# A change to a kernel

A Trainium2 kernel in raw Bass. Each change is traced through the code before it is run; then its result is given, and at the end why.

## The inputs

From the reference program:

~~~python
kernel_name = 'mk_early_fusion_d1_tok_img1024_r4_90e978'
~~~

The reference program's inputs, by name, type and shape:

~~~text
x: float32 [64, 3, 96, 96]
txt: float32 [64, 128, 256]
L0_tok_cls_token: float32 [1, 1, 256]
L0_tok_cls_pos_embedding: float32 [1, 1, 256]
L0_tok_ln1_g: float32 [768]
L0_tok_ln1_b: float32 [768]
L0_tok_W: float32 [768, 256]
L0_tok_bias: float32 [256]
L0_tok_ln2_g: float32 [256]
L0_tok_ln2_b: float32 [256]
L0_attn_W_q: float32 [256, 256]
L0_attn_W_k: float32 [256, 256]
L0_attn_W_v: float32 [256, 256]
L0_attn_W_o: float32 [256, 256]
L0_attn_W_down_kv: float32 [256, 64]
L0_attn_W_up_k: float32 [64, 256]
L0_attn_W_up_v: float32 [64, 256]
L0_ffn_ln1_w: float32 [256]
L0_ffn_ln1_b: float32 [256]
L0_ffn_ln2_w: float32 [256]
L0_ffn_ln2_b: float32 [256]
L0_ffn_attn_gate_w: float32 [256, 8]
L0_ffn_q_w: float32 [8, 256, 128]
L0_ffn_q_b: float32 [8, 128]
L0_ffn_k_w: float32 [256, 128]
L0_ffn_k_b: float32 [128]
L0_ffn_v_w: float32 [256, 128]
L0_ffn_v_b: float32 [128]
L0_ffn_o_w: float32 [8, 128, 256]
L0_ffn_o_b: float32 [8, 256]
L0_ffn_rel_table: float32 [129, 128]
L0_ffn_ff_gate_w: float32 [256, 16]
L0_ffn_ff_w1: float32 [16, 256, 128]
L0_ffn_ff_b1: float32 [16, 128]
L0_ffn_ff_w2: float32 [16, 128, 256]
L0_ffn_ff_b2: float32 [16, 256]
~~~

## The kernel

This version passes the check below. Parts that the changes do not touch are left out, as marked.

~~~python
import concourse.bass as bass
from concourse import mybir
from concourse.alu_op_type import AluOpType as ALU
from contextlib import ExitStack
F32 = mybir.dt.float32
BF16 = mybir.dt.bfloat16
U32 = mybir.dt.uint32
ACT = mybir.ActivationFunctionType
AX = mybir.AxisListType
D = 256
HALF = D // 128
PATCH, CH, GRID = 16, 3, 6
NPATCH = GRID * GRID
TXT = 128
SEQ = 1 + NPATCH + TXT
PAIR = 2 * SEQ
TT = PAIR // 3
PF = CH * PATCH * PATCH
PC = PF // 128
HEADS, HD, GROUPS = 16, 16, 4
LAT = 64
EA, EF = 8, 16
MAXP = 64
REL = 2 * MAXP + 1
SIDE = SEQ - 1 - MAXP
REM = SEQ - 128
WIDE = 384
IMG1 = WIDE - SEQ
SPAN = 2 * SEQ - 1
EPS = 1e-5
ARENA = 26200
SLOTS = [(0, 0, 0, 128, 0), (1, 0, 128, 64, 0), (1, 64, 138, 64, 1), (2, 0, 202, 128, 1)]
HEAD_STEPS = HEADS + 4
EXPERT_STEPS = (3, 5, 7, 9, 11, 13, 14, 15, 16, 17, 18, 19)
FIRST_SCORES = 6
def spread(ap, n):
    return bass.AP(ap.tensor, ap.offset, [list(ap.ap[0]), [0, n], list(ap.ap[-1])])
def columns(ap, n):
    return bass.AP(ap.tensor, ap.offset, [list(x) for x in ap.ap] + [[0, n]])
def ends_of(ap):
    return bass.AP(ap.tensor, ap.offset + 128, [list(ap.ap[0]), [SEQ, 2], [-128, 2], [1, REM]])
def at(eng, value):
    return value if isinstance(value, int) else eng.to_reg(value)
def wait_all(eng, *pairs):
    found = [(sem, at(eng, value)) for sem, value in pairs]
    for sem, value in found:
        eng.wait_ge(sem, value)
def early_fusion(nc, t, out):
    images = t["x"].shape[0]
    pairs = images // 2
    PI = min(16, images)
    PR = PI * GRID
    patch_steps = images // PI
    SCALE_Q = 128.0 ** -0.5
    ctx = ExitStack()
    with ctx:
        def sb(name, shape, dt=F32):
            return ctx.enter_context(nc.sbuf_tensor(name, shape, dt))
        arena = sb("arena", [128, ARENA])
        ends = {"early": 0, "late": 0}
        def within(when, shape):
            size = 1
            for x in shape[1:]:
                size *= x
            at = ends[when]
            ends[when] = at + size
            assert ends[when] <= ARENA, ends
            v = arena[0:shape[0], at:at + size]
            names = ["a", "b", "c", "d"][:len(shape) - 1]
            if len(names) == 1:
                return v
            return v.rearrange(f"p ({' '.join(names)}) -> p {' '.join(names)}", **dict(zip(names, shape[1:])))
        def sem(name):
            return ctx.enter_context(nc.semaphore(name))
        banks = [ctx.enter_context(nc.psum_tensor(f"bank{b}", [128, 512], F32)) for b in range(8)]
        S_BANKS = banks[0:2]
        PT, CT, HB, GB = banks[2], banks[3], banks[4], banks[5]
        ACC = banks[6:8]
        tokens_dram = nc.dram_tensor("patch_tokens", [images * NPATCH, D], F32)
        cls_dram = nc.dram_tensor("cls_rows", [2, D], F32)
        span_dram = nc.dram_tensor("rel_span", [EA, 3 * 128, SPAN], F32)
# ... lines 82 to 99 left out
        maskc = sb("maskc", [2 * REM, 2])
# ... lines 101 to 110 left out
        vbm = sb("vbm", [2 * REM, 2, 128])
# ... lines 112 to 115 left out
        fgatew = sb("fgatew", [128, HALF, EF])
# ... lines 117 to 145 left out
        x2T = within("late", [128, HALF, PAIR])
# ... lines 147 to 166 left out
        vmr = within("late", [2 * REM, 2, 2, 128])
# ... lines 168 to 224 left out
        feat_ready = sem("feat_ready")
# ... lines 226 to 248 left out
        mk_done = sem("mk_done")
        mk_act = sem("mk_act")
        mk_dve = sem("mk_dve")
# ... lines 252 to 265 left out
        fg_done = sem("fg_done")
# ... lines 267 to 276 left out
        WLOADS = 0
        block = ctx.enter_context(nc.Block())
        XN, TRAN, FEAT = 2, 4, 4
        UNITS = HEADS + EA
        PROJ, PACT = 11, 11
        @block.sync
        def _(sp):
# ... lines 284 to 319 left out
            def spans(n):
                for e in range(EA):
                    sp.wait_ge(rel_ready, at(sp, n * EA + e + 1))
                    sp.dma_start(span_dram[e].rearrange("(s p) w -> p s w", p=128), spans_of[e % 4]).then_inc(span_out[e % 4], 16)
                    if e >= 1:
                        skew(n, e - 1)
                skew(n, EA - 1)
            def skew(n, e):
                r = at(sp, n * (EA // 4 * 16) + (e // 4 + 1) * 16)
                sp.wait_ge(span_out[e % 4], r)
                base = e * 3 * 128 * SPAN
                T = span_dram[:, :, :].tensor
                for slot, row, rows, q0 in ((0, 0, 128, 0), (2, 0, 128, REM), (1, 0, REM, 128), (1, 128 - REM, REM, 0)):
                    s = bass.AP(T, base + (slot * 128 + row) * SPAN + SEQ - 1 - q0, [[SPAN - 1, rows], [1, SEQ]])
                    sp.dma_start(bias[row:row + rows, e, slot, :], s).then_inc(bias_in[e], 16)
            def store(n):
                rows = out.rearrange("b s d -> (b s) d")
                r = at(sp, n * 1 + 1)
                sp.wait_ge(y_ready, r)
                sp.dma_start(rows[bass.ds(n * PAIR, PAIR), :].rearrange("(c p) d -> p c d", p=TT), resid[:, :, :]).then_inc(stored, 16)
# ... lines 340 to 352 left out
        def _(pool):
# ... lines 354 to 363 left out
            def inverse_root(var, rstd, k):
                pool.wait_ge(var, at(pool, k))
                nc.gpsimd.tensor_tensor(rs[:, :], ve[:, :], neghalf[0:TT, 0:3], ALU.pow).then_inc(rstd, 1)
            def pair(n, more):
                for g in range(GROUPS):
                    if g:
# ... lines 370 to 376 left out
                for k in range(HALF):
                    pool.wait_ge(feat_ready, at(pool, n * FEAT + 1 + k))
                    pool.sem_inc(pool_turn, 1)
                    nc.gpsimd.tensor_copy(x1R[:, k].rearrange("p a (b r) -> p a b r", b=2), ends_of(x1T[:, k, :])).then_inc(x1r_ready, 1)
# ... lines 381 to 389 left out
        def _(act):
            def load(dst, source):
                nonlocal WLOADS
                act.dma_start(dst, source, allow_slow_non_contiguous=True).then_inc(w_in, 16)
                WLOADS += 16
# ... lines 395 to 456 left out
            def features(n, k, dst, gain):
                for c in range(HALF):
                    act.wait_ge(xn_tran, at(act, n * TRAN + 2 * k + c + 1))
                    nc.scalar.activation(dst[:, c, :], S_BANKS[c][:, 0:PAIR], ACT.Identity,
                                         bias=lnw[:, gain + 1, c:c + 1], scale=lnw[:, gain, c:c + 1]).then_inc(feat_ready, 1)
            def early_features(p, c):
                act.wait_ge(axn_tran, at(act, p * 2 + c + 1))
                nc.scalar.copy(xaT[:, c, :], GB[:, 0:PAIR]).then_inc(afeat_ready, 1)
            def take_queries(p):
                for g in range(GROUPS):
                    act.wait_ge(proj_done, at(act, p * PROJ + g + 1))
                    nc.scalar.copy(qT[:, g, :], (CT, PT)[g % 2][:, 0:PAIR]).then_inc(proj_act, 1)
            def take_latent(p):
                act.wait_ge(proj_done, at(act, p * PROJ + 5))
                nc.scalar.copy(latT[:, :], CT[0:LAT, 0:PAIR]).then_inc(proj_act, 1)
                nc.scalar.copy(latR[:, :, :].rearrange("p a (b r) -> p a b r", b=2), ends_of(CT[0:LAT, 0:PAIR])).then_inc(proj_act, 1)
            def take_keys(p):
                for g in range(GROUPS):
                    act.wait_ge(proj_done, at(act, p * PROJ + 6 + g))
                    nc.scalar.copy(kT[:, g, :], (PT, CT)[g % 2][:, 0:PAIR]).then_inc(proj_act, 1)
            def take_values(p):
                act.wait_ge(proj_done, at(act, p * PROJ + 10))
                nc.scalar.copy(v_main[:, :, :, 0:HD].rearrange("p a h d -> p (a h) d"), PT[:, :].rearrange("p (h d) -> p h d", d=HD)).then_inc(proj_act, 1)
            def softmax_row(n, u, parity):
                act.wait_ge(max_ready, at(act, n * UNITS + u + 1))
                for s in range(3):
                    acc = sums[:, s, u:u + 1] if u < HEADS else msum[:, u - HEADS, s:s + 1]
                    last = nc.scalar.activation(prob[:, parity, s, u % 2 * SEQ:(u % 2 + 1) * SEQ], sc[:, u % 2, s, :], ACT.Exp,
                                                bias=nmax[:, u % 2, s:s + 1], scale=1.0, accum_out=acc)
                last.then_inc(prob_ready, 1)
            def take_main(n, u):
                p, h = divmod(u, 2)
                act.wait_ge(pt_done, at(act, n * (3 * UNITS // 2) + 3 * p + h + 1))
                nc.scalar.copy(ptm[:, u % 4, :], PT[:, 0:WIDE]).then_inc(pt_taken, 1)
            def take_rem(n, p):
                act.wait_ge(pt_done, at(act, n * (3 * UNITS // 2) + 3 * p + 3))
                nc.scalar.copy(ptr[:, p % 2, :], PT[0:2 * REM, 0:WIDE]).then_inc(pt_taken, 1)
            def relu(m, e):
                if e == 0:
                    act.wait_ge(up_done, at(act, m * EF + 1))
                else:
                    wait_all(act, (up_done, m * EF + e + 1), (gated_ready, m * EF + e))
                nc.scalar.activation(hr[:, :], HB[:, 0:PAIR], ACT.Relu, bias=b1[:, e:e + 1], scale=1.0).then_inc(relu_ready, 1)
            def top_exp_step(n, k):
                act.wait_ge(top_diff, at(act, n * 2 + k + 1))
                rows = 128 if k == 0 else TT
                nc.scalar.activation(ge[0:rows, :], gd[0:rows, :], ACT.Exp).then_inc(top_exp, 1)
            def gate_rows(m):
                act.wait_ge(fg_tran, at(act, m * 2 + 1))
                nc.scalar.copy(gatesT_f[:, :], HB[0:EF, 0:PAIR]).then_inc(fgT_ready, 1)
                act.wait_ge(fg_tran, at(act, m * 2 + 2))
                nc.scalar.copy(partsT[:, :], GB[0:3 * EF, 0:PAIR]).then_inc(fgT_ready, 1)
            def latent_attention(n, m):
                e = 0
                for h in range(HEAD_STEPS):
                    if h % 2 == 0 and h >= 4:
                        take_rem(n, (h - 4) // 2)
                    if h >= 6 and h % 4 == 2:
                        g = (h - 6) // 4
                        act.wait_ge(pv_done, at(act, n * (GROUPS + EA) + g + 1))
                        nc.scalar.copy(cts[:, :], CT[:, 0:PAIR]).then_inc(cts_ready, 1)
                    if 2 <= h < HEADS + 2:
                        take_main(n, h - 2)
                    if h == 2 and m is not None:
                        gate_rows(m)
                    if h < HEADS:
                        softmax_row(n, h, (h // 2) % 2)
                    if m is not None and h in EXPERT_STEPS:
                        relu(m, e)
                        e += 1
                if m is not None:
                    for e in range(len(EXPERT_STEPS), EF):
                        relu(m, e)
            def mixture_of_attention(n, more):
                features(n, 0, x1T, 0)
                act.wait_ge(mk_done, at(act, n * 4 + 1))
                nc.scalar.activation(kmT[:, :], HB[:, 0:PAIR], ACT.Identity, bias=kb[:, 0:1], scale=1.0).then_inc(mk_act, 1)
                top_exp_step(n, 0)
                for e in range(EA + 1):
                    if e < EA:
                        act.wait_ge(q_done, at(act, n * EA + e + 1))
                        nc.scalar.activation(qm[:, e, :], (HB, GB)[e % 2][:, 0:PAIR], ACT.Identity, bias=qbs[:, e:e + 1], scale=SCALE_Q).then_inc(q_ready, 1)
                    if e >= 1:
                        x = e - 1
                        if x >= 4:
                            wait_all(act, (rel_done, n * EA + x + 1), (span_out[x % 4], n * (EA // 4 * 16) + 16))
                        else:
                            act.wait_ge(rel_done, at(act, n * EA + x + 1))
                        nc.scalar.copy(spans_of[x % 4][:, :, SIDE:SIDE + REL],
                                       (CT, PT)[x % 2][:, 0:3 * REL].rearrange("p (s r) -> p s r", s=3)).then_inc(rel_mid, 1)
                    if e >= FIRST_SCORES + 1:
                        softmax_row(n, HEADS + e - FIRST_SCORES - 1, 0)
                wait_all(act, (span_out[0], n * (EA // 4 * 16) + 32), (span_out[1], n * (EA // 4 * 16) + 32))
                for x in range(2, EA + 5):
                    if x % 2 == 0 and 4 <= x < EA + 4:
                        take_rem(n, (HEADS + x - 4) // 2)
                    if 2 <= x < EA + 2:
                        take_main(n, HEADS + x - 2)
                    if x < EA:
                        softmax_row(n, HEADS + x, x // 2 % 2)
                    if 4 <= x < EA + 4:
                        e = x - 4
                        act.wait_ge(pv_done, at(act, n * (GROUPS + EA) + GROUPS + e + 1))
                        nc.scalar.copy(cm[:, e % 2, :], (CT, HB)[e % 2][:, 0:PAIR]).then_inc(cts_ready, 1)
                    if more and x in (6, 7):
                        early_features(n + 1, x - 6)
                if more:
                    take_queries(n + 1)
                features(n, 1, x2T, 2)
                if more:
                    take_latent(n + 1)
                top_exp_step(n, 1)
                if more:
                    take_keys(n + 1)
                    take_values(n + 1)
            early_features(0, 0)
            early_features(0, 1)
            take_queries(0)
            take_latent(0)
            take_keys(0)
            take_values(0)
            latent_attention(0, None)
            mixture_of_attention(0, True)
            with act.Fori(0, pairs - 2) as n:
                latent_attention(n + 1, n)
                mixture_of_attention(n + 1, True)
            latent_attention(pairs - 1, pairs - 2)
            mixture_of_attention(pairs - 1, False)
            gate_rows(pairs - 1)
            for e in range(EF):
                relu(pairs - 1, e)
        @block.vector
        def _(dve):
            count = [0]
            def link(i):
                count[0] += 1
                return i.then_inc(dve_step, 1)
            def linked():
                dve.wait_ge(dve_step, count[0])
            def restart():
                linked()
                dve.sem_clear(dve_step)
                count[0] = 0
            dve.wait_ge(w_in, WLOADS)
            nc.vector.tensor_tensor(clsr[:], clsr[:], clsp[:], ALU.add).then_inc(cls_sum, 1)
            link(nc.vector.tensor_tensor(peb[:], peb[:], spread(tln2b[0:PR, :], GRID), ALU.add))
            link(nc.vector.tensor_tensor(wk_v[:, 0], wk_v[:, 0], wk_v[:, 1], ALU.add))
            link(nc.vector.tensor_copy(pick[:], pick_f[:]))
            link(nc.vector.tensor_scalar(qbs[:], qb[:], SCALE_Q, None, ALU.mult))
            link(nc.vector.tensor_scalar(vbm[:, 0, :], vb[0:2 * REM, :], maskc[:, 0:1], None, ALU.mult))
            nc.vector.tensor_scalar(vbm[:, 1, :], vb[0:2 * REM, :], maskc[:, 1:2], None, ALU.mult).then_inc(setup_dve, 1)
            dve.wait_ge(setup_pe, 1)
            for k in range(HALF):
# ... lines 610 to 614 left out
            for step in range(patch_steps):
# ... lines 616 to 622 left out
                linked()
                nc.vector.tensor_scalar(pve[:, :], pmv[:, :, 1], EPS, None, ALU.add).then_inc(pvar, 1)
                dve.wait_ge(prstd, 2 * step + 1)
                def normalize(w):
                    u = step * GRID + w
                    if u >= 2:
                        dve.wait_ge(ptran, 2 * (u - 1))
                    i = nc.vector.tensor_scalar(xpn[:, u % 2, :].rearrange("r (q w) -> r q w", w=PATCH), xw[:, w],
                                                pmv[:, w, 0:1], prs[:, w:w + 1], ALU.subtract, ALU.mult)
                    i.then_inc(pnorm, 1)
                normalize(0)
# ... lines 634 to 636 left out
                for w in range(GRID):
                    u = step * GRID + w
                    dve.wait_ge(pmm, u + 1)
                    nc.vector.tensor_tensor(ytok[:, w, :], (CT, PT)[u % 2][0:PR, 0:D], tbias[0:PR, :], ALU.add).then_inc(padd, 1)
                    dve.wait_ge(padd, u + 1)
                    link(nc.vector.bn_stats(pst[:, w, 0, :], ytok[:, w, :]))
# ... lines 643 to 648 left out
                linked()
                nc.vector.tensor_scalar(pve[:, :], pmv[:, :, 1], EPS, None, ALU.add).then_inc(pvar, 1)
                dve.wait_ge(prstd, 2 * step + 2)
                for w in range(GRID):
                    link(nc.vector.tensor_scalar(ytok[:, w, :], ytok[:, w, :], pmv[:, w, 0:1], prs[:, w:w + 1], ALU.subtract, ALU.mult))
                linked()
                link(nc.vector.tensor_tensor(ytok[:], ytok[:], spread(ln2g[0:PR, :], GRID), ALU.mult))
                linked()
                nc.vector.tensor_tensor(ytok[:], ytok[:], peb[:], ALU.add).then_inc(ptok, 1)
            def variance(x, var):
                for j in range(3):
                    link(nc.vector.bn_stats(st[:, j, :], x[:, j, :]))
                linked()
                for j in range(3):
                    link(nc.vector.bn_aggr(mv[:, j, :], st[:, j, :]))
                linked()
                nc.vector.tensor_scalar(ve[:, :], mv[:, :, 1], EPS, None, ALU.add).then_inc(var, 1)
            def normalized(rstd, k, x, dst, done):
                dve.wait_ge(rstd, at(dve, k))
                for j in range(3):
                    last = nc.vector.tensor_scalar(dst[:, j, :], x[:, j, :], mv[:, j, 0:1], rs[:, j:j + 1], ALU.subtract, ALU.mult)
                    if j < 2 or done is None:
                        link(last)
                if done is not None:
                    last.then_inc(done, 1)
# ... lines 674 to 694 left out
            def scores(n, u):
                if u < 2:
                    dve.wait_ge(sc_done, at(dve, n * UNITS + u + 1))
                    if not (isinstance(n, int) and n == 0):
                        dve.wait_ge(prob_ready, at(dve, n * UNITS + u - 1))
                else:
                    wait_all(dve, (sc_done, n * UNITS + u + 1), (prob_ready, n * UNITS + u - 1))
                s = S_BANKS[u % 2][:, 0:3 * SEQ].rearrange("p (s k) -> p s k", s=3)
                if u < HEADS:
                    i = nc.vector.tensor_tensor(sc[:, u % 2], s, decay[:], ALU.mult)
                else:
                    e = u - HEADS
                    dve.wait_ge(bias_in[e], at(dve, n * 64 + 64))
                    i = nc.vector.tensor_tensor(sc[:, u % 2], s, bias[:, e], ALU.add)
                i.then_inc(sc_taken, 1)
                dve.wait_ge(sc_taken, at(dve, n * UNITS + u + 1))
                nc.vector.tensor_reduce(nmax[:, u % 2, :], sc[:, u % 2], AX.X, ALU.max, negate=True).then_inc(max_ready, 1)
            def gate_hidden(m, e):
                if e >= 2:
                    wait_all(dve, (relu_ready, m * EF + e + 1), (down_done, m * EF + e - 1))
                else:
                    dve.wait_ge(relu_ready, at(dve, m * EF + e + 1))
                nc.vector.tensor_tensor(hg[:, e % 2, :], GB[:, 0:PAIR], hr[:, :], ALU.mult).then_inc(gated_ready, 1)
            def finish(m):
                dve.wait_ge(down_done, at(dve, m * EF + EF))
                link(nc.vector.tensor_tensor(resid[:, 0:2, :], ACC[0][0:TT, :].rearrange("p (c d) -> p c d", c=2), resid[:, 0:2, :], ALU.add))
                nc.vector.tensor_tensor(resid[:, 2, :], ACC[1][0:TT, 0:D], resid[:, 2, :], ALU.add).then_inc(y_ready, 1)
            def remainder_values(p):
                dve.wait_ge(proj_done, at(dve, p * PROJ + 11))
                link(nc.vector.tensor_tensor(v_rem[:, 0, :, 0:HD], CT[0:2 * REM, 0:D].rearrange("p (h d) -> p h d", d=HD), maskr[:], ALU.mult))
                nc.vector.tensor_tensor(v_rem[:, 1, :, 0:HD], CT[0:2 * REM, D:2 * D].rearrange("p (h d) -> p h d", d=HD), maskr[:], ALU.mult).then_inc(proj_dve, 1)
            def latent_attention(n, m):
                e = 0
                for h in range(HEAD_STEPS):
                    if h >= 4 and h % 4 == 0 and h <= HEADS:
                        g = h // 4 - 1
                        dve.wait_ge(prob_ready, at(dve, n * UNITS + h))
                        nc.vector.reciprocal(rsum[:, :, 4 * g:4 * g + 4], sums[:, :, 4 * g:4 * g + 4]).then_inc(rsum_ready, 1)
                    if h < HEADS:
                        scores(n, h)
                    if h >= 7 and h % 4 == 3:
                        g = (h - 7) // 4
                        wait_all(dve, (rb_done, n * GROUPS + g + 1), (cts_ready, n * (GROUPS + EA) + g + 1))
                        rb = bass.AP(CT[:, :].tensor, 0, [list(CT[:, :].ap[0]), [IMG1, 2], [1, SEQ]])
                        nc.vector.tensor_tensor(ctn[:, g, :].rearrange("p (a q) -> p a q", a=2), rb,
                                                cts[:, :].rearrange("p (a q) -> p a q", a=2), ALU.mult).then_inc(ctn_ready, 1)
                    if m is not None and h in EXPERT_STEPS:
                        gate_hidden(m, e)
                        e += 1
            def mixture_of_attention(n, m, more):
                e = len(EXPERT_STEPS)
                if m is not None:
                    gate_hidden(m, e)
                    e += 1
                dve.wait_ge(oproj_done, at(dve, n * 1 + 1))
                link(nc.vector.tensor_tensor(h1[:, 0:2, :], S_BANKS[0][0:TT, :].rearrange("p (c d) -> p c d", c=2), h_in[:, 0:2, :], ALU.add))
                nc.vector.tensor_tensor(h1[:, 2, :], S_BANKS[1][0:TT, 0:D], h_in[:, 2, :], ALU.add).then_inc(h_free, 1)
                dve.wait_ge(h_free, at(dve, n * 1 + 1))
                variance(h1, var_ready)
                if m is not None:
                    gate_hidden(m, e)
                    e += 1
                normalized(rstd_ready, n * 3 + 1, h1, src, None)
                linked()
                variance(src, var_ready)
                if m is not None:
                    gate_hidden(m, e)
                    e += 1
                normalized(rstd_ready, n * 3 + 2, src, xn, xn_ready)
                if m is not None:
                    while e < EF:
                        gate_hidden(m, e)
                        e += 1
                    finish(m)
                dve.wait_ge(mk_done, at(dve, n * 4 + 2))
                nc.vector.tensor_copy(glog[:, :, 0:EA], PT[:, 0:3 * EA].rearrange("p (s e) -> p s e", s=3)).then_inc(mk_dve, 1)
                dve.wait_ge(mk_dve, at(dve, n * 3 + 1))
                dve.sem_inc(vector_turn, 1)
                gates_of(n, 0, 128, range(3), EA, gates_a).then_inc(gates_ready, 1)
                def clipped(x):
                    dve.wait_ge(rel_mid, at(dve, n * EA + x + 1))
                    rows = spans_of[x % 4]
                    link(nc.vector.tensor_copy(rows[:, :, 0:SIDE], columns(rows[:, :, SIDE], SIDE)))
                    nc.vector.tensor_copy(rows[:, :, SIDE + REL:SPAN], columns(rows[:, :, SIDE + REL - 1], SIDE)).then_inc(rel_ready, 1)
                def weigh(e):
                    dve.wait_ge(prob_ready, at(dve, n * UNITS + HEADS + e + 1))
                    link(nc.vector.reciprocal(mrs[:, e, :], msum[:, e, :]))
                    linked()
                    link(nc.vector.tensor_tensor(mw[:, e, :], mrs[:, e, :], gates_a[:, :, e], ALU.mult))
                    linked()
                    for s in range(3):
                        p = prob[:, e // 2 % 2, s, e % 2 * SEQ:(e % 2 + 1) * SEQ]
                        last = nc.vector.tensor_scalar(p, p, mw[:, e, s:s + 1], None, ALU.mult)
                        if s < 2:
                            link(last)
                    last.then_inc(mw_ready, 1)
                for x in range(EA - 1):
                    clipped(x)
                    if x == 4:
                        dve.wait_ge(gates_tran, at(dve, n * 1 + 1))
                        nc.vector.tensor_copy(gatesT_a[:, :].rearrange("e (a q) -> e a q", a=2),
                                              bass.AP(ACC[1][:, :].tensor, 0, [[ACC[1][:, :].ap[0][0], EA], [IMG1, 2], [1, SEQ]])).then_inc(gatesT_ready, 1)
                    if x >= FIRST_SCORES - 1:
                        scores(n, HEADS + x - FIRST_SCORES + 1)
                clipped(EA - 1)
                weigh(0)
                dve.wait_ge(mk_done, at(dve, n * 4 + 3))
                nc.vector.tensor_tensor(vm[:, :, :, :].rearrange("p b a d -> p (b a) d"), GB[:, :].rearrange("p (c d) -> p c d", c=4), spread(vb[:, :], 4), ALU.add).then_inc(mk_dve, 1)
                dve.wait_ge(mk_done, at(dve, n * 4 + 4))
                for par in range(2):
                    for a in range(2):
                        last = nc.vector.scalar_tensor_tensor(out=vmr[:, par, a, :], in0=HB[0:2 * REM, a * 128:(a + 1) * 128],
                                                              scalar=maskc[:, par:par + 1], in1=vbm[:, par, :],
                                                              op0=ALU.mult, op1=ALU.add)
                        if par + a < 2:
                            link(last)
                last.then_inc(mk_dve, 1)
                for x in range(2, EA + 1):
                    if x < EA:
                        scores(n, HEADS + x)
                    weigh(x - 1)
                    if more and x == 2:
                        dve.wait_ge(h_loaded, at(dve, n * LOADS + 2 * LOADS))
                        variance(h_in, avar_ready)
                    if more and x == 4:
                        normalized(arstd_ready, n + 2, h_in, xn, axn_ready)
                dve.wait_ge(moa_done, at(dve, n * 1 + 1))
                link(nc.vector.tensor_tensor(x2[:, 0:2, :], ACC[0][0:TT, :].rearrange("p (c d) -> p c d", c=2), src[:, 0:2, :], ALU.add))
                link(nc.vector.tensor_tensor(x2[:, 2, :], ACC[1][0:TT, 0:D], src[:, 2, :], ALU.add))
                linked()
                variance(x2, var_ready)
                if m is not None:
                    dve.wait_ge(stored, at(dve, m * 16 + 16))
                link(nc.vector.tensor_tensor(resid[:], x2[:], h1[:], ALU.add))
                normalized(rstd_ready, n * 3 + 3, x2, xn, xn_ready)
                dve.wait_ge(fg_done, at(dve, n * 1 + 1))
                link(nc.vector.tensor_copy(glog[0:TT], GB[0:TT, 0:3 * EF].rearrange("p (s e) -> p s e", s=3)))
                linked()
                link(gates_of(n, 1, TT, range(3), EF, gates_f))
                linked()
                link(nc.vector.tensor_copy(gpb[:, :, 0, :], gates_f[:]))
                linked()
                link(nc.vector.tensor_tensor(grest[:], gates_f[:], gpb[:, :, 0, :], ALU.subtract))
                linked()
                link(nc.vector.tensor_copy(gpb[:, :, 1, :], grest[:]))
                linked()
                link(nc.vector.tensor_tensor(gparts[:, :, 2, :], grest[:], gpb[:, :, 1, :], ALU.subtract))
                nc.vector.tensor_copy(gparts[:, :, 0:2, :].rearrange("p s a e -> p s (a e)"), gpb[:, :, 0:2, :].rearrange("p s a e -> p s (a e)")).then_inc(fgates_ready, 1)
                if more:
                    remainder_values(n + 1)
            dve.wait_ge(h_loaded, LOADS)
            variance(h_in, avar_ready)
            normalized(arstd_ready, 1, h_in, xn, axn_ready)
            remainder_values(0)
            latent_attention(0, None)
# ... lines 850 to 861 left out
        def _(pe):
            mm = nc.tensor.matmul
            I = ident
            pe.wait_ge(setup_dve, 1)
# ... lines 866 to 870 left out
            for k in range(HALF):
                for c in range(HALF):
                    last = mm(CT[:, k * LAT:(k + 1) * LAT], wkvT[:, c, k * 128:(k + 1) * 128], wdown[:, c, :], start=c == 0, stop=c == HALF - 1)
            last.then_inc(setup_pe, 1)
            pe.wait_ge(setup_dve, 3)
            pe.wait_ge(wpad_in, 16 * (HALF + 1 + 4))
            columns_ = patch_steps * GRID
            def embed(u):
                pe.wait_ge(pfeat, 2 * u + 2)
                if u >= 2:
                    pe.wait_ge(padd, u - 1)
                for k in range(PC):
                    last = mm((CT, PT)[u % 2][0:PR, 0:D], xpT[:, u % 2, k, :], wt[:, k, :], start=k == 0, stop=k == PC - 1)
                last.then_inc(pmm, 1)
            for u in range(columns_):
                if u and u % GRID == 0:
                    embed(u - 1)
                pe.wait_ge(pnorm, u + 1)
                for half in range(2):
                    if u:
                        pe.wait_ge(pfeat, 2 * (u - 1) + half + 1)
                    for c in range(3):
                        k = 3 * half + c
                        last = nc.tensor.transpose(S_BANKS[half][:, c * PR:(c + 1) * PR], xpn[:, u % 2, k * 128:(k + 1) * 128], I[0:PR, 0:PR])
                    last.then_inc(ptran, 1)
                if u % GRID:
                    embed(u - 1)
            embed(columns_ - 1)
            def transposes(n, k):
                pe.wait_ge(xn_ready, at(pe, n * XN + k + 1))
                for c in range(HALF):
                    for j in range(3):
                        last = nc.tensor.transpose(S_BANKS[c][:, j * TT:(j + 1) * TT], xn[:, j, c * 128:(c + 1) * 128], I[0:TT, 0:TT])
                    last.then_inc(xn_tran, 1)
            def early_transposes(p, c):
                pe.wait_ge(axn_ready, at(pe, p + 1)) if c == 0 else pe.wait_ge(afeat_ready, at(pe, p * 2 + 1))
                for j in range(3):
                    last = nc.tensor.transpose(GB[:, j * TT:(j + 1) * TT], xn[:, j, c * 128:(c + 1) * 128], I[0:TT, 0:TT])
                last.then_inc(axn_tran, 1)
            def project(n, part):
                def taken(k):
                    pe.wait_ge(proj_act, at(pe, n * PACT + k))
                if part == 0:
                  pe.wait_ge(afeat_ready, at(pe, n * 2 + 2))
                  for g in range(GROUPS):
                    if g >= 2:
                        taken(g - 1)
                    for k in range(HALF):
                        last = mm((CT, PT)[g % 2][:, 0:PAIR], wq[:, k, 4 * g:4 * g + 4, :].rearrange("p h d -> p (h d)"), xaT[:, k, :], start=k == 0, stop=k == 1)
                    last.then_inc(proj_done, 1)
                if part == 1:
                  taken(3)
                  for k in range(HALF):
                    last = mm(CT[0:LAT, 0:PAIR], wlat[:, k, :], xaT[:, k, :], start=k == 0, stop=k == 1)
                  last.then_inc(proj_done, 1)
                if part == 2:
                  taken(6)
                  for g in range(GROUPS):
                    if g >= 2:
                        taken(5 + g)
                    mm((PT, CT)[g % 2][:, 0:PAIR], wupk[:, 4 * g:4 * g + 4, :].rearrange("p h d -> p (h d)"), latT[:, :], start=True, stop=True).then_inc(proj_done, 1)
                if part == 3:
                  taken(9)
                  halves = wupv[:, :].rearrange("l (h b d) -> l b h d", b=2, d=HD)
                  places = PT[:, :].rearrange("p (a h b d) -> p a b h d", a=2, b=2, d=HD)
                  for a in range(2):
                      for b in range(2):
                          k0 = a * SEQ + b * REM
                          last = mm(places[:, a, b], latT[:, k0:k0 + 128], halves[:, b], start=True, stop=True, skip_group_check=True)
                  last.then_inc(proj_done, 1)
                  taken(10)
                  for a in range(2):
                      last = mm(CT[0:2 * REM, a * D:(a + 1) * D], latR[:, a, :], wupv[:, :], start=True, stop=True)
                  last.then_inc(proj_done, 1)
            def head_scores(n, h):
                g, j = divmod(h, 4)
                if h == 0:
                    pe.wait_ge(proj_act, at(pe, n * PACT + 11))
                if h >= 2:
                    pe.wait_ge(sc_taken, at(pe, n * UNITS + h - 1))
                for s, row, col, rows, a in SLOTS:
                    last = mm(S_BANKS[h % 2][row:row + rows, s * SEQ:(s + 1) * SEQ], qT[32 * j:32 * j + HD, g, col:col + rows],
                              kT[32 * j:32 * j + HD, g, a * SEQ:(a + 1) * SEQ], start=True, stop=True, tile_position=(32 * j, row))
                last.then_inc(sc_done, 1)
            def tran_main(n, u):
                p, h = divmod(u, 2)
                k = n * (3 * UNITS // 2) + 3 * p + h
                ready = prob_ready if u < HEADS else mw_ready
                value = n * UNITS + u + 1 if u < HEADS else n * EA + (u - HEADS) + 1
                if u == 0:
                    pe.wait_ge(ready, at(pe, value))
                else:
                    wait_all(pe, (ready, value), (pt_taken, k))
                for s in range(3):
                    last = nc.tensor.transpose(PT[:, s * 128:(s + 1) * 128], prob[:, p % 2, s, (SEQ + REM) * h:(SEQ + REM) * h + 128], I[:])
                last.then_inc(pt_done, 1)
            def tran_rem(n, p):
                pe.wait_ge(pt_taken, at(pe, n * (3 * UNITS // 2) + 3 * p + 2))
                for s in range(3):
                    last = nc.tensor.transpose(PT[0:2 * REM, s * 128:(s + 1) * 128], prob[:, p % 2, s, 128:128 + 2 * REM], I[:])
                last.then_inc(pt_done, 1)
            def group_values(n, g):
                value = n * (3 * UNITS // 2) + 6 * g + 6
                if g:
                    wait_all(pe, (pt_taken, value), (ctn_ready, n * GROUPS + g))
                else:
                    wait_all(pe, (pt_taken, value), (proj_dve, n + 1))
                for a in range(2):
                    q0 = a * IMG1
                    for j in range(4):
                        mm(CT[32 * j:32 * j + 32, a * SEQ:(a + 1) * SEQ], v_main[:, a, 4 * g + j, :], ptm[:, j, q0:q0 + SEQ],
                           start=True, stop=False, tile_position=(0, 32 * j))
                    for j in range(4):
                        last = mm(CT[32 * j:32 * j + 32, a * SEQ:(a + 1) * SEQ], v_rem[:, a, 4 * g + j, :], ptr[:, j // 2, q0:q0 + SEQ],
                                  start=False, stop=True, tile_position=(0, 32 * j))
                last.then_inc(pv_done, 1)
            def group_divisors(n, g):
                wait_all(pe, (rsx_ready, n * GROUPS + g + 1), (cts_ready, n * (GROUPS + EA) + g + 1))
                for s in range(3):
                    last = mm(CT[:, s * 128:(s + 1) * 128], rsx[:, s, :], I[:], start=True, stop=True)
                last.then_inc(rb_done, 1)
            def out_project(n):
                pe.wait_ge(ctn_ready, at(pe, n * GROUPS + GROUPS))
                pe.wait_ge(sc_taken, at(pe, n * UNITS + HEADS))
                for j in range(3):
                    for g in range(GROUPS):
                        last = mm(S_BANKS[j // 2][0:TT, (j % 2) * D:(j % 2 + 1) * D], ctn[:, g, j * TT:(j + 1) * TT], wo[:, g, :],
                                  start=g == 0, stop=g == GROUPS - 1)
                last.then_inc(oproj_done, 1)
            def expert_up(m, e):
                if e == 0:
                    wait_all(pe, (fgT_ready, m * 2 + 2))
                else:
                    wait_all(pe, (relu_ready, m * EF + e))
                for k in range(HALF):
                    mm(HB[:, 0:PAIR], w1[:, e, k, :], x2T[:, k, :], start=k == 0, stop=k == 1)
                if e:
                    wait_all(pe, (gated_ready, m * EF + e))
                mm(GB[:, 0:PAIR], pick[:, e, :], partsT[:, :], start=True, stop=True).then_inc(up_done, 1)
            def gate_rows(m):
                pe.wait_ge(fgates_ready, at(pe, m + 1))
                for j in range(3):
                    last = nc.tensor.transpose(HB[0:EF, j * TT:(j + 1) * TT], gates_f[:, j, :], I[0:TT, 0:TT])
                last.then_inc(fg_tran, 1)
                for j in range(3):
                    last = nc.tensor.transpose(GB[0:3 * EF, j * TT:(j + 1) * TT], gparts[:, j, :, :].rearrange("p a e -> p (a e)"), I[0:TT, 0:TT])
                last.then_inc(fg_tran, 1)
            def into_tiles(first, last_, lhs, rhs, seq_start):
                for j in range(3):
                    i = mm(ACC[j // 2][0:TT, (j % 2) * D:(j % 2 + 1) * D], lhs(j), rhs,
                           start=seq_start and j != 1, stop=last_, skip_group_check=True)
                return i
            def expert_down(m, e):
                if e == 0:
                    into_tiles(True, False, lambda j: gatesT_f[:, j * TT:(j + 1) * TT], b2[:, :], True)
                pe.wait_ge(gated_ready, at(pe, m * EF + e + 1))
                into_tiles(False, e == EF - 1, lambda j: hg[:, e % 2, j * TT:(j + 1) * TT], w2[:, e, :], False).then_inc(down_done, 1)
# ... lines 1028 to 1055 left out
            def expert_scores(n, x):
                for s, row, col, rows, a in SLOTS:
                    last = mm(S_BANKS[x % 2][row:row + rows, s * SEQ:(s + 1) * SEQ], qm[:, x, col:col + rows], kmT[:, a * SEQ:(a + 1) * SEQ],
                              start=True, stop=True, tile_position=(0, row))
                last.then_inc(sc_done, 1)
            def values(n):
                for b in range(2):
                    for a in range(2):
                        k0 = a * SEQ + b * REM
                        for k in range(HALF):
                            last = mm(GB[:, (2 * b + a) * 128:(2 * b + a + 1) * 128], x1T[:, k, k0:k0 + 128], vw[:, k, :], start=k == 0, stop=k == 1)
                last.then_inc(mk_done, 1)
                pe.wait_ge(x1r_ready, at(pe, n * HALF + 2))
                for a in range(2):
                    for k in range(HALF):
                        last = mm(HB[0:2 * REM, a * 128:(a + 1) * 128], x1R[:, k, a, :], vw[:, k, :], start=k == 0, stop=k == 1)
                last.then_inc(mk_done, 1)
            def mixture_of_attention(n, m, more):
                pe.wait_ge(h_free, at(pe, n * 1 + 1))
                transposes(n, 0)
                if m is not None:
                    expert_down(m, EF - 1)
                pe.wait_ge(feat_ready, at(pe, n * FEAT + 2))
                for k in range(HALF):
                    last = mm(HB[:, 0:PAIR], kw[:, k, :], x1T[:, k, :], start=k == 0, stop=k == 1)
                last.then_inc(mk_done, 1)
                for s, row, col, rows, a in SLOTS:
                    for k in range(HALF):
                        last = mm(PT[row:row + rows, s * EA:(s + 1) * EA], x1T[:, k, col:col + rows], gatew[:, k, :], start=k == 0, stop=k == 1, tile_position=(0, row))
                last.then_inc(mk_done, 1)
                for e in range(EA + 1):
                    if e < EA:
# ... lines 1088 to 1091 left out
                        for k in range(HALF):
                            last = mm((HB, GB)[e % 2][:, 0:PAIR], qw[:, e, k, :], x1T[:, k, :], start=k == 0, stop=k == 1)
                        last.then_inc(q_done, 1)
                    if e >= 1:
# ... lines 1096 to 1098 left out
                        elif x == 1:
                            wait_all(pe, (q_ready, n * EA + x + 1), (mk_dve, n * 3 + 1))
                        else:
                            pe.wait_ge(q_ready, at(pe, n * EA + x + 1))
                        for s, row, col, rows, a in SLOTS:
                            last = mm((CT, PT)[x % 2][row:row + rows, s * REL:(s + 1) * REL], qm[:, x, col:col + rows], relT[:, :],
                                      start=True, stop=True, tile_position=(0, row))
                        last.then_inc(rel_done, 1)
                    if e == 4:
                        if m is not None:
                            wait_all(pe, (gates_ready, n + 1), (y_ready, m + 1))
                        else:
                            pe.wait_ge(gates_ready, at(pe, n + 1))
                        for s in range(3):
# ... lines 1113 to 1120 left out
                for x in range(2, EA + 5):
                    if x % 2 == 0 and 4 <= x < EA + 4:
                        tran_rem(n, (HEADS + x - 4) // 2)
                    if x < EA:
                        pe.wait_ge(sc_taken, at(pe, n * UNITS + HEADS + x - 1))
                        expert_scores(n, x)
                    if 2 <= x < EA + 2:
                        tran_main(n, HEADS + x - 2)
                    base = n * (GROUPS + EA) + GROUPS
                    if 4 <= x < EA + 4:
                        e = x - 4
                        p = (HEADS + e) // 2
                        if e >= 2:
                            wait_all(pe, (pt_taken, n * (3 * UNITS // 2) + 3 * p + 3), (cts_ready, base + e - 1))
                        else:
                            wait_all(pe, (pt_taken, n * (3 * UNITS // 2) + 3 * p + 3), (mk_dve, n * 3 + 3))
                        for a in range(2):
                            q0 = a * IMG1
                            bank = (CT, HB)[e % 2]
                            mm(bank[:, a * SEQ:(a + 1) * SEQ], vm[:, e % 2, a, :], ptm[:, e % 4, q0:q0 + SEQ], start=True, stop=False)
                            last = mm(bank[:, a * SEQ:(a + 1) * SEQ], vmr[:, e % 2, a, :], ptr[:, p % 2, q0:q0 + SEQ], start=False, stop=True)
                        last.then_inc(pv_done, 1)
                    if more and x in (6, 7):
                        early_transposes(n + 1, x - 6)
                    if x >= 5:
                        e = x - 5
                        pe.wait_ge(cts_ready, at(pe, base + e + 1))
                        last = into_tiles(False, e == EA - 1, lambda j: cm[:, e % 2, j * TT:(j + 1) * TT], ow[:, e, :], False)
                last.then_inc(moa_done, 1)
                if more:
                    project(n + 1, 0)
                transposes(n, 1)
                if more:
                    project(n + 1, 1)
                pe.wait_ge(feat_ready, at(pe, n * FEAT + 4))
                for j in range(3):
                    for k in range(HALF):
                        last = mm(GB[0:TT, j * EF:(j + 1) * EF], x2T[:, k, j * TT:(j + 1) * TT], fgatew[:, k, :], start=k == 0, stop=k == 1)
                last.then_inc(fg_done, 1)
                if more:
                    project(n + 1, 2)
                    project(n + 1, 3)
            early_transposes(0, 0)
            early_transposes(0, 1)
            for part in range(4):
                project(0, part)
            latent_attention(0, None)
            mixture_of_attention(0, None, True)
            with pe.Fori(0, pairs - 2) as n:
                latent_attention(n + 1, n)
                mixture_of_attention(n + 1, n, True)
            latent_attention(pairs - 1, pairs - 2)
            mixture_of_attention(pairs - 1, pairs - 2, False)
            gate_rows(pairs - 1)
            expert_up(pairs - 1, 0)
            for e in range(1, EF):
                expert_up(pairs - 1, e)
                expert_down(pairs - 1, e - 1)
            expert_down(pairs - 1, EF - 1)
LOADS = 16 * 8
def constants():
    import numpy as np
    f = np.float32
    c = {"ident": np.eye(128, dtype=f)}
    y, x = np.meshgrid(np.arange(GRID), np.arange(GRID), indexing="ij")
    omega = np.arange(D // 4, dtype=f) / f(D // 4 - 1)
    omega = (f(1.0) / np.power(f(10000.0), omega)).astype(f)
    y = y.reshape(-1)[:, None].astype(f) * omega[None]
    x = x.reshape(-1)[:, None].astype(f) * omega[None]
    pe = np.concatenate((np.sin(x), np.cos(x), np.sin(y), np.cos(y)), axis=1).astype(f)
    c["pe"] = np.ascontiguousarray(np.tile(pe.reshape(GRID, GRID, D), (16, 1, 1)))
    k = np.arange(SEQ, dtype=f)
    dec = np.ones((128, 3, SEQ), f)
    for s, row, col, rows, a in SLOTS:
        q = np.arange(rows) + col - a * SEQ
        q = np.clip(q, 0, SEQ - 1).astype(f)
        dec[row:row + rows, s] = np.exp(f(-0.01) * np.abs(q[:, None] - k[None])) / f(16.0)
    c["decay"] = dec
    top = (np.arange(2 * REM) < REM)
    even = (np.arange(HEADS) % 2 == 0)
    c["mask_rows"] = np.ascontiguousarray(np.repeat((top[:, None] == even[None])[:, :, None], HD, 2).astype(f))
    c["mask_cols"] = np.stack([top, ~top], 1).astype(f)
    c["iota"] = np.tile(np.arange(EF, dtype=f), (128, 1))
# ... lines 1204 to 1208 left out
def kernel(**inputs):
# ... lines 1210 to 1214 left out
    for name, a in {**inputs, **constants()}.items():
        a = np.ascontiguousarray(a)
        arrays[f"in_{name}"] = a
        aps[name] = nc.dram_tensor(f"in_{name}", a.shape, mybir.dt.from_np(a.dtype), kind="ExternalInput").ap()
    shape = (inputs["x"].shape[0], SEQ, D)
    out = nc.dram_tensor("out", shape, F32, kind="ExternalOutput").ap()
# ... lines 1221 to 1224 left out
~~~

## The check

Each version is built for the chip and then run in the instruction-level simulator with its race detector on. The run must end, and the outputs must be finite and agree with the reference within bounds. A version can fail by a data race, a semaphore race, a deadlock, NaN or inf, wrong values, a read of memory that it has not written, or a refusal by the build. The simulator fills memory that was never written with NaN and refuses most reads of bytes that still belong to an earlier tile.

## Change 1, to the kernel above

~~~diff
--- before.py
+++ after.py
@@ -796,24 +796,25 @@
                                               bass.AP(ACC[1][:, :].tensor, 0, [[ACC[1][:, :].ap[0][0], EA], [IMG1, 2], [1, SEQ]])).then_inc(gatesT_ready, 1)
                     if x >= FIRST_SCORES - 1:
                         scores(n, HEADS + x - FIRST_SCORES + 1)
+                weigh(0)
                 clipped(EA - 1)
-                weigh(0)
                 dve.wait_ge(mk_done, at(dve, n * 4 + 3))
                 nc.vector.tensor_tensor(vm[:, :, :, :].rearrange("p b a d -> p (b a) d"), GB[:, :].rearrange("p (c d) -> p c d", c=4), spread(vb[:, :], 4), ALU.add).then_inc(mk_dve, 1)
-                dve.wait_ge(mk_done, at(dve, n * 4 + 4))
-                for par in range(2):
-                    for a in range(2):
-                        last = nc.vector.scalar_tensor_tensor(out=vmr[:, par, a, :], in0=HB[0:2 * REM, a * 128:(a + 1) * 128],
-                                                              scalar=maskc[:, par:par + 1], in1=vbm[:, par, :],
-                                                              op0=ALU.mult, op1=ALU.add)
-                        if par + a < 2:
-                            link(last)
-                last.then_inc(mk_dve, 1)
                 for x in range(2, EA + 1):
                     if x < EA:
                         scores(n, HEADS + x)
                     weigh(x - 1)
-                    if more and x == 2:
+                    if x == 2:
+                        dve.wait_ge(mk_done, at(dve, n * 4 + 4))
+                        for par in range(2):
+                            for a in range(2):
+                                last = nc.vector.scalar_tensor_tensor(out=vmr[:, par, a, :], in0=HB[0:2 * REM, a * 128:(a + 1) * 128],
+                                                                      scalar=maskc[:, par:par + 1], in1=vbm[:, par, :],
+                                                                      op0=ALU.mult, op1=ALU.add)
+                                if par + a < 2:
+                                    link(last)
+                        last.then_inc(mk_dve, 1)
+                    if more and x == 3:
                         dve.wait_ge(h_loaded, at(dve, n * LOADS + 2 * LOADS))
                         variance(h_in, avar_ready)
                     if more and x == 4:
@@ -907,7 +908,14 @@
                 for j in range(3):
                     last = nc.tensor.transpose(GB[:, j * TT:(j + 1) * TT], xn[:, j, c * 128:(c + 1) * 128], I[0:TT, 0:TT])
                 last.then_inc(axn_tran, 1)
-            def project(n, part):
+            def gate_logits(n, j):
+                if j == 0:
+                    pe.wait_ge(feat_ready, at(pe, n * FEAT + 4))
+                for k in range(HALF):
+                    last = mm(GB[0:TT, j * EF:(j + 1) * EF], x2T[:, k, j * TT:(j + 1) * TT], fgatew[:, k, :], start=k == 0, stop=k == 1)
+                if j == 2:
+                    last.then_inc(fg_done, 1)
+            def project(n, part, logits_of=None):
                 def taken(k):
                     pe.wait_ge(proj_act, at(pe, n * PACT + k))
                 if part == 0:
@@ -928,6 +936,8 @@
                   for g in range(GROUPS):
                     if g >= 2:
                         taken(5 + g)
+                    if g >= 1 and logits_of is not None:
+                        gate_logits(logits_of, g - 1)
                     mm((PT, CT)[g % 2][:, 0:PAIR], wupk[:, 4 * g:4 * g + 4, :].rearrange("p h d -> p (h d)"), latT[:, :], start=True, stop=True).then_inc(proj_done, 1)
                 if part == 3:
                   taken(9)
@@ -1152,14 +1162,11 @@
                 transposes(n, 1)
                 if more:
                     project(n + 1, 1)
-                pe.wait_ge(feat_ready, at(pe, n * FEAT + 4))
-                for j in range(3):
-                    for k in range(HALF):
-                        last = mm(GB[0:TT, j * EF:(j + 1) * EF], x2T[:, k, j * TT:(j + 1) * TT], fgatew[:, k, :], start=k == 0, stop=k == 1)
-                last.then_inc(fg_done, 1)
-                if more:
-                    project(n + 1, 2)
+                    project(n + 1, 2, n)
                     project(n + 1, 3)
+                else:
+                    for j in range(3):
+                        gate_logits(n, j)
             early_transposes(0, 0)
             early_transposes(0, 1)
             for part in range(4):
~~~

### Trace

1. Hunks in order, no verdict.
 - DVE `mixture_of_attention`: `weigh(0)` moves before `clipped(EA - 1)`. Touches `prob`, `mrs`, `mw`, `mw_ready`, `spans_of[3]`, `rel_ready`.
 - DVE: the `vmr` block (wait `mk_done` n*4+4, reads `HB`, third `mk_dve` increment of the pair) moves into loop trip x == 2, after `weigh(1)`.
 - DVE: `variance(h_in, avar_ready)` moves from x == 2 to x == 3. Touches `st`, `mv`, `ve`, `avar_ready`.
 - PE: new `gate_logits(n, j)`. It writes `GB[0:TT, j*EF:(j+1)*EF]`, waits `feat_ready` n*4+4 at j == 0, and increments `fg_done` at j == 2.
 - PE: `project` takes `logits_of`; in part 2, trips g = 1, 2, 3 issue `gate_logits(logits_of, g - 1)` after `taken(5 + g)`.
 - PE: the old logits block is removed. With `more`, `project(n + 1, 2, n)` does the logits; otherwise three direct calls do.

2. Does the earlier `weigh(0)` starve? It waits `prob_ready` n*24+17. ACT gives that at e = 7 by `softmax_row(n, HEADS + e - FIRST_SCORES - 1, 0)`, unit 16, which needs `max_ready` n*24+17. DVE gives that in `scores(n, 16)` at x = 5, already issued. Before that softmax, ACT copies x = 6 of the relative rows, waiting `rel_done` and `span_out[2]` n*32+16. Neither needs `clipped(7)`: the first use of span buffer 2 needs only `clipped(2)`. The wait is met.

3. Does `weigh(0)` read `gates_a` before it is complete? At x == 4 DVE has `dve.wait_ge(gates_tran, ...)`, and the PE waited `gates_ready` n+1 before its e == 4 work. The transpose's own lines are left out, but the printed waits form the chain from gates to `gates_tran`. The `prob` columns 0:SEQ of parity 0 were written by unit 16, which `prob_ready` covers, while ACT's unit 17 writes columns SEQ:2*SEQ. No overlap.

4. Does delaying `clipped(7)` block anyone that `weigh(0)` needs? `sp` waits `rel_ready` n*8+8 for span 7. ACT waits `span_out[0]` and `span_out[1]` n*32+32 (spans 4 and 5) before its second loop. Those need `rel_ready` up to n*8+6. No circle.

5. The `vmr` move. PE reads `vmr` at x = 4 and x = 5, each with `(mk_dve, n * 3 + 3)`. What must PE pass first? x = 2: `sc_taken` n*24+17, then `mw_ready` n*8+1. x = 3: `sc_taken` +18 and `mw_ready` +2. x = 4: `sc_taken` +19, then `mw_ready` +3. DVE at x = 2: `scores(18)` needs `sc_done` +19, produced at PE x = 2, and `prob_ready` +17; then `weigh(1)`; then the `vmr` writes. Nothing there waits on PE x = 4. `mk_done` n*4+4 comes from `values(n)`, whose call is in left-out lines. HB's next printed writer is PV with e = 1, behind the same `mk_dve` wait. The order of the three `mk_dve` increments (logits, vm, vmr) is kept. The three linked writes are collected by the next `linked()` in `weigh(2)`.

6. The `variance` move. x == 3 gives `avar_ready`, Pool's `inverse_root` answers, and `normalized(arstd_ready, n + 2, ...)` runs at x == 4. Between them only `scores(4)` and `weigh(3)` run, and neither writes `mv` or `ve`. PE consumes `axn_ready` at x = 6. The Pool lines around this are left out, and nothing printed ties them to the old spot.

7. New operands: each matmul has `x2T` slices of TT = PAIR/3 columns and `fgatew` of EF = 16 columns, with output `GB[0:TT, 16j:16j+16]`, the same as the removed ones. `start=k == 0` clears the bits of GB only, since PT and CT are other banks. Each j closes its own group before the next starts, so bit clearing harms no open sum. GB was last read by ACT in `early_features(n+1, 1)`, and PE waited `afeat_ready` (n+1)*2+2 in part 0. Safe.

8. Removed waits: `feat_ready` n*4+4 once stood before `project(n + 1, 2)`; now it stands at g = 1. Is the g = 0 matmul `PT[:, 0:PAIR]` from `latT` still guarded? `taken(6)` stands at the head of part 2. ACT issues `take_latent(n+1)` after `features(n, 1, x2T, 2)`, and its two increments make 5 and 6. PT's last query reader was g = 3, count 4, so that matmul is ordered.

9. Now PE part 2 for n = 0, with n+1 = 1 and PACT = 11:
 - `taken(6)`: `proj_act` >= 17. g = 0: matmul, `proj_done` 17.
 - g = 1: `gate_logits(0, 0)` waits `feat_ready` 4, met; matmul into CT, `proj_done` 18.
 - g = 2: `taken(7)`: `proj_act` >= 18. Only after it come `gate_logits(0, 1)` and the g = 2 matmul.
 - g = 3: `taken(8)`, then `gate_logits(0, 2)`, which raises `fg_done` to 1.
 Who raises `proj_act` to 18? The increments per pair are four queries, two latent copies (17 in all here), then `take_keys(1)` with g = 0. No DVE or Pool line shown increments `proj_act`.

10. What does ACT do before `take_keys(1)`? The order printed is:
 `features(n, 1, x2T, 2)`, `take_latent(n + 1)`, `top_exp_step(n, 1)`, `take_keys(n + 1)`.
 `top_exp_step(0, 1)` begins with `act.wait_ge(top_diff, at(act, n * 2 + k + 1))`, value 2. ACT's own instruction stream stalls there, so `take_keys` is not reached.

11. Who raises `top_diff` to 2? The body of `gates_of` is left out. The printed calls are `gates_of(n, 0, 128, ...)` and `gates_of(n, 1, TT, ...)`, and ACT's two steps use k = 0 with 128 rows and k = 1 with TT rows, value n*2+k+1: one increment per call. The second call follows `dve.wait_ge(fg_done, at(dve, n * 1 + 1))` and the `glog` copy out of GB, the data from which it computes. So `top_diff` 2 needs `fg_done` 1.

12. Does the circle close? PE at g = 2 waits for `proj_act` 18; ACT waits for `top_diff` 2 before giving it; DVE waits for `fg_done` 1 before giving that; PE gives `fg_done` only at g = 3, behind `taken(7)`. Could a value already be present from elsewhere? `fg_done` is incremented only in `gate_logits` at j == 2 in the printed code, and this is pair 0, so nothing is left over. In the earlier version all three logit tiles and `fg_done` were issued before `project(n + 1, 2)`, so ACT could pass `top_exp_step` first. The circle is closed on every schedule.

13. Does anything fail before that point? Steps 2 to 8 leave no earlier printed fault. The `else` branch, for the last pair, issues all three tiles at once and is sound, but it is not reached. The forecast is a hang in pair 0: PE on `proj_act`, ACT on `top_diff`, DVE on `fg_done`. The one unseen link is the place of the `top_diff` increment within `gates_of`, strongly fixed by the k = 1 arguments.

Verdict before the run: it deadlocks (chance of passing: 3 in 100).

### Result

The version deadlocked.

~~~text
DeadlockException: Deadlock detected!
simulate(): machine quiescent with 58 timeline(s) still parked — deadlock:
  core 0 I-1060: parked on SemWait { wait: SyncWait { sync_type: semaphore, id: 154, ant_name: Some("top_diff"), wait_mode: sem_ge_imm, wait_value: Some(2), wait_reg: None }, receive_overhead_ns: 8 }
  core 0 I-161: parked on SemWait { wait: SyncWait { sync_type: semaphore, id: 122, ant_name: Some("h_free"), wait_mode: sem_ge_reg, wait_value: None, wait_reg: Some("SP_tmp_158") }, receive_overhead_ns: 0 }
  core 0 I-2696: parked on SemWait { wait: SyncWait { sync_type: semaphore, id: 178, ant_name: Some("fg_done"), wait_mode: sem_ge_imm, wait_value: Some(1), wait_reg: None }, receive_overhead_ns: 7 }
[cut]
~~~

## Trying a fix

Step 12 found this circle: `top_diff` at 2 is ACT's row, `fg_done` at 1 DVE's; PE's `proj_act` row lies in the cut, and SP's `h_free` row follows behind. ACT must drain the keys before `top_exp_step(n, 1)`, which keeps the logits spread over the key groups.

~~~diff
--- before.py
+++ after.py
@@ -566,7 +566,8 @@
                 if more:
                     take_latent(n + 1)
+                if more:
+                    take_keys(n + 1)
                 top_exp_step(n, 1)
                 if more:
-                    take_keys(n + 1)
                     take_values(n + 1)
             early_features(0, 0)
~~~

The key copies need only `proj_done` counts that PE gives before or with the logits, so `taken(7)` and `taken(8)` pass, `fg_done` rises and ACT's exponential follows. The increments of `proj_act` keep their order, and 11 still comes last. `ge` and `gd` are not touched by the key copies. The remaining risk is the moved `vmr` and `variance` blocks, which lean on unseen PE and Pool lines and ran only once before the hang. Chance of passing: 88 in 100.

The patched version passed the check.

The run confirms that pair 0 gets past the circle and that the moved blocks hold in the simulator; the patched version was not run on a chip. The patch cures the fault and keeps the spread logits. It gives up the exponential ahead of the key copies. The forecast's "before or with the logits" fails for the fourth copy: its `proj_done` comes after `gate_logits(0, 2)`. The patch text's "must" is too strong: issuing all three tiles at g = 1 would also serve, untested. That PE's row lies in the cut, and that SP's `h_free` row follows behind, are inferences: the message as printed shows no row of PE, and SP's `h_free` wait is in left-out lines.

## Why change 1 failed

The deciding rule comes from the code: a wait is met only if the engine that must signal can reach its signal in its own program order. Change 1 put `fg_done` behind `taken(7)` and `taken(8)`, which wait for key copies, while ACT's order put a wait that depends on `fg_done` ahead of the key copies. Before the change, PE issued all three logit tiles and `fg_done` ahead of part 2, so that order did no harm. The Trainium skill's hang-debugging page names unsatisfiable semaphore waits as a cause of hangs, so a chip would hang too (not run).

The trace in hindsight. The forecast of a deadlock was right, and steps 9 to 12 decided it.

Step 1 is wrong in a detail: `taken(5 + g)` stands under `if g >= 2`, so `gate_logits(logits_of, 0)` at g = 1 has no such wait before it. Step 9 traces that trip rightly.

Step 6 is loose in a detail: "only `scores(4)` and `weigh(3)` run". The call is `scores(n, HEADS + x)` with x = 4, unit 20. It still writes neither `mv` nor `ve`.

Step 11 rested on the left-out body of `gates_of`. The parked waits agree with its inference, and so does the pass once ACT's order was changed. Steps 3, 5 and 6 also leaned on left-out lines. The patched version keeps those DVE moves, and it passed the check.

To carry over. When the instruction that signals a result is spread among steps with waits of their own, trace who satisfies each wait now standing before the signal. Check whether that engine's program order first puts a wait that depends on the same signal.
